# A change to a kernel

A Trainium2 kernel in raw Bass. Each change is traced through the code before it is run; then its result is given, and at the end why.

## The inputs

From the reference program:

~~~python
kernel_name = 'mk_xattn_seq_d2_seqx_r4_b6f3cc'
~~~

The reference program's inputs, by name, type and shape:

~~~text
x: float32 [8, 512, 256]
ctx_1024: float32 [8, 1601, 256]
mask_SxS_fc0: float32 [512, 512]
L0_xattn_wq: float32 [256, 256]
L0_xattn_wk: float32 [256, 256]
L0_xattn_wv: float32 [256, 256]
L0_xattn_wo: float32 [256, 256]
L0_xattn_bo: float32 [256]
L0_xattn_gq: float32 [256]
L0_xattn_gkv: float32 [256]
L1_xattn_attn_ln_w: float32 [256]
L1_xattn_attn_ln_b: float32 [256]
L1_xattn_q_w: float32 [256, 256]
L1_xattn_q_b: float32 [256]
L1_xattn_k_w: float32 [256, 256]
L1_xattn_v_w: float32 [256, 256]
L1_xattn_v_b: float32 [256]
L1_xattn_o_w: float32 [256, 256]
L1_xattn_o_b: float32 [256]
L1_xattn_cross_ln_w: float32 [256]
L1_xattn_cross_ln_b: float32 [256]
L1_xattn_cq_w: float32 [256, 256]
L1_xattn_cq_b: float32 [256]
L1_xattn_ck_w: float32 [256, 256]
L1_xattn_cv_w: float32 [256, 256]
L1_xattn_cv_b: float32 [256]
L1_xattn_co_w: float32 [256, 256]
L1_xattn_co_b: float32 [256]
L1_xattn_mlp_ln_w: float32 [256]
L1_xattn_mlp_ln_b: float32 [256]
L1_xattn_fc1_w: float32 [1024, 256]
L1_xattn_fc1_b: float32 [1024]
L1_xattn_fc2_w: float32 [256, 1024]
L1_xattn_fc2_b: float32 [256]
~~~

## The kernel

This version passes the check below. Parts that the changes do not touch are left out, as marked.

~~~python
from contextlib import ExitStack
import concourse.bass as bass
import concourse.mybir as mybir
P = 128
B, S, D = 8, 512, 256
H, DH = 16, 16
KV = 1601
F = 1024
GH = 4
NG = H // GH
GW = GH * DH
VH = DH + 1
DC = D // P
FC = F // P
NQT = S // P
KVT = -(-KV // P)
SCALE = DH ** -0.5
EPS_RMS, EPS_LN = 1e-6, 1e-5
# ... lines 19 to 25 stand in the diff
NP = 2
FLAT = GH * NG * KV
ROW_NAMES = ["L0_xattn_gq", "L0_xattn_bo", "L1_xattn_v_b", "L1_xattn_o_b",
             "L1_xattn_cv_b", "L1_xattn_co_b", "L1_xattn_fc2_b"]
COL_NAMES = ["L0_xattn_gq", "L0_xattn_gkv", "L1_xattn_attn_ln_w", "L1_xattn_attn_ln_b",
             "L1_xattn_cross_ln_w", "L1_xattn_cross_ln_b", "L1_xattn_mlp_ln_w", "L1_xattn_mlp_ln_b",
             "L1_xattn_q_b", "L1_xattn_cq_b", "L1_xattn_fc1_b"]
# ... lines 33 to 39 left out
class Count:
    def __init__(self, sems, unit=1, start=1):
        self.sems, self.unit = sems, unit
        self.base, self.per = {}, {}
        self.total = [start] * len(sems)
    def plan(self, stage, uses, times=B):
# ... lines 46 to 49 left out
    def sem(self, k):
        return self.sems[k % len(self.sems)]
    def before(self, stage, b, k):
        s = k % len(self.sems)
        fixed = (self.base[stage][s] + k // len(self.sems)) * self.unit
        return self.sems[s], b * (self.per[stage][s] * self.unit) + fixed
    def done(self, stage, b, k):
        sem, value = self.before(stage, b, k)
        return sem, value + self.unit
# ... lines 59 to 66 left out
        self.rows = [min(P, keys - t * P) for t in range(self.KT)]
        self.max_uses = MAX_ROWS * self.NCH
# ... lines 69 to 71 left out
L0, SELF, CROSS = Stage("L0", 0, KV, False), Stage("self", 1, S, True), Stage("cross", 2, KV, False)
STAGES = (L0, SELF, CROSS)
class Body:
    def __init__(self, st, kind, r=0):
        self.st, self.kind, self.r = st, kind, r
# ... lines 77 to 90 left out
        if self.tail_st is not None:
            items = self.tail_st.tail
            if kind == "end":
                at = [0] * len(items)
            elif st.KT > 4:
                at = [n for n in range(1, st.steps) if n % 3 == 1 and not self.small[n]]
            else:
                at = [1, 2, 3, 4, 5, 8, 9, 10, 11, 12, 13, 14, 15]
# ... lines 99 to 127 left out
def build(nc, a, out):
    ctx = ExitStack()
    with ctx:
# ... lines 131 to 133 left out
        def sems(name, n=1, unit=1):
            counts.append(Count([ctx.enter_context(nc.semaphore(f"{name}{i}" if n > 1 else name)) for i in range(n)], unit))
            return counts[-1]
        def sem(name):
            return ctx.enter_context(nc.semaphore(name))
# ... lines 139 to 151 left out
        w_names = ["L0_xattn_wq", "L0_xattn_wk", "L0_xattn_wv", "L0_xattn_wo",
# ... lines 153 to 156 left out
        mask_q = sb("mask_q", [P, NQT, S])
        mask_k = sb("mask_k", [P, S // P, S])
        x_res = sb("x_res", [P, NQT, D])
        x_new = sb("x_new", [P, NQT, D])
        x_hat = sb("x_hat", [P, NQT, D])
# ... lines 162 to 165 left out
        proj = sb("proj", [P, 2, S])
        parts = sb("parts", [P, 2, 3, S], BF16)
        rows = sb("rows", [P, len(ROW_NAMES), D])
        row = {n: rows[:, i] for i, n in enumerate(ROW_NAMES)}
        cols = sb("cols", [P, len(COL_NAMES), DC])
        col = {n: cols[:, i] for i, n in enumerate(COL_NAMES[:-1])}
        fc1_b = sb("fc1_b", [P, FC])
        q_bias = sb("q_bias", [P, 2, DC])
        ident = sb("ident", [P, P])
        ident_b = sb("ident_b", [P, P], BF16)
        neg_half = sb("neg_half", [P, KVT + NQT])
        NTT = KVT + NQT
# ... lines 178 to 180 left out
        rstd = sb("rstd", [P, NTT])
        part_max = sb("part_max", [P, GH * NQT * 4])
        neg_max = sb("neg_max", [P, GH * NQT])
        max_parts = sb("max_parts", [P, MR * GH * NQT], BF16)
        max_rows = sb("max_rows", [MR * GH * NQT, P], BF16)
        junk = sb("junk", [P, MB, S], BF16)
        recip = sb("recip", [P, NQT, GH])
        f32_flat = keys_flat[:, :].bitcast(F32)
        c_tok = f32_flat[:, 0:KVT * D].rearrange("p (t d) -> p t d", t=KVT)
        at = KVT * D
# ... lines 191 to 200 stand in the diff
        o_ps = psum[:, 6]
        small = psum[:, 7]
        def tok(dr, b):
            return dr[bass.ds(b, 1)].rearrange("b (t p) d -> p (b t) d", p=P)
        def staged(t, r=P):
            return v_stage[0:r, :, t, :, 0:DH]
# ... lines 207 to 212 stand in the diff
        ident_made = sem("ident_made")
        bias_made = sem("bias_made")
        consts_set = sem("consts_set")
        norm_step = sems("norm_step")
        rstd_made = sems("rstd_made")
        hat_made = sems("hat_made")
        big_full = sems("bank_full", 8)
        turned = sems("turned")
        proj_made = sems("proj_made", 2)
        rest_step = sems("rest_step", 2)
        rest_made = sems("rest_made", 2)
        parts_made = sems("parts_made", 2)
        parts_stored = sems("parts_stored", 2, 16)
        v_made = sems("v_made")
        v_stored = sems("v_stored", unit=16)
        xn_made = sems("xn_made")
        xn_stored = sems("xn_stored", unit=16)
        N_LOADS = len(K_PARTS) + len(Q_PARTS) + 1
        group_loaded = sems("group_loaded", NG, 16 * N_LOADS)
        max_rows_loaded = sems("max_rows_loaded", NG, 16 * MR)
        ones_set = sem("ones_set")
        s_full = sems("scores_ready", SB)
        masked_done = sems("masked", SB)
        exp_done = sems("exp_done", SB)
        pv_done = sems("weighted_sum_added", NP)
        m_full = sems("max_scores_ready", MB)
# ... lines 239 to 244 stand in the diff
        o_moved = sems("sums_in_sbuf")
        recip_made = sems("reciprocal_made")
        res_loaded = sems("residual_loaded", unit=16)
        res_made = sems("residual_made")
        x_stored = sems("x_stored", unit=16)
# ... lines 250 to 253 left out
        fc_loaded = sem("fc_weights_loaded")
        h_loaded = sems("h_loaded", unit=16)
        f_full = sems("fc_bank_full", 8)
        gelu_done = sems("gelu_done")
        y_made = sems("y_made")
        waited = {"dve": sem("vector_waited"), "sp": sem("sync_waited")}
        with nc.Block() as block:
            @block.sync
            def _(sp):
# ... lines 263 to 271 left out
        plan = [("turn", c, ts) for c in range(DC) for ts in t_groups]
        plan += [("xturn", c, None) for c in range(DC)]
        splits = []
        for n in range(2):
            for o in range(DC):
                for ch in L0.chunks:
                    splits.append((n, o, ch))
                    plan.append(("key", n, (o, ch)))
            plan += [("value", n, ts) for ts in v_pairs]
            if n == 0:
                for o in range(DC):
                    splits.append(("q", o, (0, S)))
# ... lines 284 to 296 stand in the diff
                reader.append((turned, t))
                t += 1
            elif kind == "value":
                reader.append((v_made, v))
                v += 1
            else:
                reader.append((proj_made, u))
                u += 1
        with nc.Block() as block:
            @block.sync
            def _(sp):
                def load_tokens(b):
                    full = (KVT - 1) * P
                    src = a["ctx"][bass.ds(b, 1), 0:full, :].rearrange("b (t p) d -> p (b t) d", p=P)
                    sp.dma_start(c_tok[:, 0:KVT - 1, :], src).then_inc(ctx_loaded.sem(0), 16)
                    rest = a["ctx"][bass.ds(b, 1), full:KV, :].rearrange("b p d -> p (b d)")
                    sp.dma_start(c_tok[0:KV - full, KVT - 1, :], rest).then_inc(ctx_loaded.sem(0), 16)
                    sp.dma_start(x_res[:, :, :], tok(a["x"], b)).then_inc(xin_loaded.sem(0), 16)
                def load_raw(b):
# ... lines 316 to 331 stand in the diff
                        if kind == "xturn" and n == DC - 1:
                            sp.wait_ge(*xn_made.done(A, b, 0))
                            sp.dma_start(tok(x_dram[0], b), x_new[:, :, :]).then_inc(xn_stored.sem(0), 16)
                            if not last:
                                sp.wait_ge(*turned.done(A, b, n_turn - 1))
                                load_tokens(b + 1)
                        if kind in ("key", "query"):
                            sp.wait_ge(*parts_made.done(A, b, u))
                            settle(sp, "sp")
                            j, o, (c0, cw) = splits[u]
                            dst = q_dram[0] if j == "q" else k_dram[kv_jobs[j][0].index]
                            dst = dst[bass.ds(b, 1), :, o * P:(o + 1) * P, c0:c0 + cw].rearrange("b a p t -> p (b a) t")
                            sp.dma_start(dst, parts[:, u % 2, :, 0:cw]).then_inc(parts_stored.sem(u), 16)
                            u += 1
                        if kind == "value" and what is v_pairs[-1]:
                            sp.wait_ge(*v_made.done(A, b, (n + 1) * n_v - 1))
                            dst = v_dram[kv_jobs[n][0].index][bass.ds(b, 1)].rearrange("b g p e -> p (b g) e")
                            sp.dma_start(dst, v_stage[:, :].rearrange("p g t j e -> p g (t j e)")).then_inc(v_stored.sem(0), 16)
                    if not last:
                        sp.wait_ge(*big_full.done(A, b, len(plan) - 1))
                        load_raw(b + 1)
# ... lines 353 to 358 stand in the diff
                    sp.wait_ge(*parts_stored.done(A, B - 1, u))
            @block.gpsimd
            def _(pool):
                nc.gpsimd.memset(ident[:, :], 0.0).then_inc(ident_made, 1)
                nc.gpsimd.memset(ident_b[:, :], 0.0).then_inc(ident_made, 1)
                pool.wait_ge(ident_made, 2)
                for m in (ident, ident_b):
                    nc.gpsimd.affine_select(out=m[:, :], in_=m[:, :], compare_op=ALU.not_equal, fill=1.0, base=0,
                                            pattern=[[-1, P]], channel_multiplier=1).then_inc(ident_made, 1)
# ... lines 368 to 402 stand in the diff
                        last = nc.vector.bn_stats(stats[0:r, t, :], src)
                    last.then_inc(norm_step.sem(0), 1)
                    dve.wait_ge(*norm_step.done(A, b, 0))
                    settle(dve, "dve")
                    for t, src, r in tiles:
                        last = nc.vector.bn_aggr(mean_var[0:r, t, :], stats[0:r, t, :])
                    last.then_inc(norm_step.sem(0), 1)
                    dve.wait_ge(*norm_step.done(A, b, 1))
                    nc.vector.tensor_tensor(spread[:, 0, :], mean_var[:, :, 0], mean_var[:, :, 0], ALU.mult).then_inc(norm_step.sem(0), 1)
# ... lines 412 to 423 stand in the diff
                            cw = splits[u][2][1]
                            f, p = proj[:, u % 2, 0:cw], parts[:, u % 2, :, 0:cw]
                            dve.wait_ge(*proj_made.done(A, b, u))
# ... lines 427 to 432 stand in the diff
                            dve.wait_ge(*big_full.done(A, b, k))
                            if what is v_pairs[0]:
                                dve.wait_ge(*v_stored.before(A, b, n))
                            for i, t in enumerate(what):
                                r = L0.rows[t]
                                dst = staged(t, r)
                                src = by_head(psum[0:r, k % 8, i * D:(i + 1) * D])
                                if bias is None:
                                    last = nc.vector.tensor_copy(dst, src)
                                else:
                                    last = nc.vector.tensor_tensor(dst, src, by_head(bias[0:r]), ALU.add)
# ... lines 444 to 449 stand in the diff
                with act.Fori(0, B) as b:
                    u = 0
                    for k, (kind, n, what) in enumerate(plan):
                        bank = psum[:, k % 8]
                        if kind in ("turn", "xturn"):
                            act.wait_ge(*big_full.done(A, b, k))
                        if kind == "turn":
                            t0, t1 = what[0] * P, min(what[-1] * P + P, KV)
                            nc.scalar.activation(c_norm[:, n, t0:t1], bank[:, 0:t1 - t0], ACT.Copy,
                                                 scale=col["L0_xattn_gkv"][:, n:n + 1]).then_inc(turned.sem(0), 1)
                        if kind == "xturn":
                            nc.scalar.activation(hT[:, n, :], bank[:, :], ACT.Copy,
                                                 scale=col["L0_xattn_gq"][:, n:n + 1]).then_inc(turned.sem(0), 1)
                        if kind in ("key", "query"):
                            cw = splits[u][2][1]
                            act.wait_ge(*big_full.done(A, b, k))
                            act.wait_ge(*parts_stored.before(A, b, u))
                            scale = SCALE if kind == "query" else 1.0
                            nc.scalar.activation(proj[:, u % 2, 0:cw], bank[:, 0:cw], ACT.Copy, scale=scale)
                            nc.scalar.activation(parts[:, u % 2, 0, 0:cw], bank[:, 0:cw], ACT.Copy, scale=scale).then_inc(proj_made.sem(u), 1)
                            u += 1
            @block.tensor
# ... lines 472 to 484 stand in the diff
                        if kind == "turn":
                            pe.wait_ge(*hat_made.done(A, b, what[-1]))
                            for i, t in enumerate(what):
                                r = L0.rows[t]
                                last = nc.tensor.transpose(bank[:, i * P:i * P + r], c_tok[0:r, t, n * P:(n + 1) * P], ident[0:r, 0:r])
                        if kind == "xturn":
                            pe.wait_ge(*hat_made.done(A, b, NTT - 1))
                            for t in range(NQT):
                                last = nc.tensor.transpose(bank[:, t * P:(t + 1) * P], x_hat[:, t, n * P:(n + 1) * P], ident[:, :])
                        if kind == "key" and what == (0, L0.chunks[0]):
                            if n == 0:
                                pe.wait_ge(*turned.done(A, b, DC * len(t_groups) - 1))
                            else:
                                pe.wait_ge(*raw_loaded.done(A, b, 0))
                        if kind == "query" and n == 0:
                            pe.wait_ge(*turned.done(A, b, n_turn - 1))
                        if kind == "key":
                            o, (c0, cw) = what
                            for c in range(DC):
                                last = nc.tensor.matmul(bank[:, 0:cw], kv_jobs[n][1][:, c, o * P:(o + 1) * P],
                                                        kv_jobs[n][3][:, c, c0:c0 + cw], start=c == 0, stop=c == DC - 1)
                        if kind == "query":
                            for c in range(DC):
                                last = nc.tensor.matmul(bank[:, :], w["L0_xattn_wq"][:, c, n * P:(n + 1) * P], hT[:, c, :],
                                                        start=c == 0, stop=c == DC - 1)
                        if kind == "value":
                            for i, t in enumerate(what):
                                r = L0.rows[t]
                                for c in range(DC):
# ... lines 514 to 524 stand in the diff
                            (rest_made, n_split[st.name]), (parts_made, n_split[st.name]), (parts_stored, n_split[st.name]),
                            (v_stored, st is L0)):
                c.plan(st.name, int(uses))
        for c in (small_full, small_free):
            c.plan("start", 1, 1)
            for st in STAGES:
                for kind, times in (("first", 1), ("mid", B - 2), ("last", 1)):
                    c.plan(f"{st.name} {kind}", len(Body(st, kind).order), times)
            c.plan(f"{CROSS.name} end", len(Body(CROSS, "end").order), 1)
        def small_at(count, body, item, done):
            use = body.order.index(item)
# ... lines 536 to 554 left out
        with nc.Block() as block:
            @block.sync
            def _(sp):
                def load_group(st, b, k):
# ... lines 559 to 562 left out
                    loaded = group_loaded.sem(k)
# ... lines 564 to 577 left out
                def stores_done(st, b, all_of_b):
                    at = Count.done if all_of_b else Count.before
# ... lines 580 to 609 left out
                def body(bd):
                    st, KT = bd.st, bd.st.KT
                    if bd.tail_st is not None:
                        sp.wait_ge(*t_step.before(bd.tail_st.name, bd.tail_b, 0))
                        sp.dma_start(x_res[:, :, :], tok(x_dram[bd.tail_st.index], bd.tail_b)).then_inc(res_loaded.sem(0), 16)
                    if bd.kind == "first" and bd.tail_st is not None:
                        stores_done(bd.tail_st, B - 1, False)
                    for i in steps(bd):
                        g, t = divmod(i, KT)
                        to = bd.following(g + 3) if bd.kind != "end" else None
                        if t == 1 and to:
                            if g:
                                sp.wait_ge(*pv_done.done(st.name, bd.b, g * KT - 1))
                            elif bd.kind == "first" and bd.tail_st is not None:
                                sp.wait_ge(*pv_done.done(bd.tail_st.name, B - 1, bd.tail_st.steps - 1))
                            else:
                                sp.wait_ge(*pv_done.before(st.name, bd.b, (st.steps - 1) % NP))
                            if to[0] is not st and g == 1:
                                stores_done(st, B - 2, False)
                            load_group(*to)
                        for kind, item in bd.small[i]:
                            if kind == "tail":
                                store_tail(bd, item)
                            if kind == "max":
# ... lines 634 to 639 stand in the diff
            @block.gpsimd
            def _(pool):
                for g in range(NG):
                    words = keys_flat[PR:PR + MR, g * GH * KV:(g + 1) * GH * KV].bitcast(F32)
                    nc.gpsimd.memset(words, BF16_ONES).then_inc(ones_set, 1)
                pool.wait_ge(ones_set, NG)
                def body(bd):
                    st, b = bd.tail_st, bd.tail_b
                    if st is None:
                        return
                    pool.wait_ge(*res_loaded.done(st.name, b, 0))
                    nc.gpsimd.tensor_tensor(x_res[:, :, :], x_res[:, :, :], out_b[st.name].unsqueeze(1).broadcast_to([P, NQT, D]),
                                            ALU.add).then_inc(res_made.sem(0), 1)
                    pool.wait_ge(*t_step.done(st.name, b, 2))
                    nc.gpsimd.tensor_tensor(rstd[:, 0:NQT], spread[:, 0, 0:NQT], neg_half[:, 0:NQT], ALU.pow).then_inc(t_rstd.sem(0), 1)
                    for u in range(len(tail_splits(st))):
                        pool.wait_ge(*rest_made.done(st.name, b, u))
                        nc.gpsimd.tensor_tensor(parts[:, u % 2, 2, :], proj[:, u % 2, :], parts[:, u % 2, 1, :],
                                                ALU.subtract).then_inc(parts_made.sem(u), 1)
                bodies(pool, body)
            @block.tensor
            def _(pe):
                def group_maxima(to, some):
# ... lines 663 to 668 left out
                    for n in some:
                        r, c = divmod(n, st.NCH)
                        j, qt = divmod(r, NQT)
                        c0, cw = st.chunks[c]
                        use = k * st.max_uses + n
# ... lines 674 to 681 left out
                def scores(st, b, i, heads):
# ... lines 683 to 686 left out
                    for j in heads:
                        use = GH * i + j
# ... lines 689 to 691 left out
                def weighted_sums(st, b, i):
# ... lines 693 to 698 left out
                    for j in range(GH):
                        last = nc.tensor.matmul(o_ps[32 * j:32 * j + VH, :], values[0:r, g, t, j, :],
# ... lines 701 to 740 left out
                def body(bd):
                    for i in steps(bd):
                        to, some = bd.share(i)
                        third = -(-len(some) // 3)
                        if bd.kind != "end":
                            scores(bd.st, bd.b, i, (0, 1))
                            group_maxima(to, some[:third])
                            scores(bd.st, bd.b, i, (2, 3))
                            group_maxima(to, some[third:2 * third])
                        if i:
                            weighted_sums(bd.st, bd.b, i - 1)
                        elif bd.tail_st is not None:
                            weighted_sums(bd.tail_st, bd.tail_b, bd.tail_st.steps - 1)
                        group_maxima(to, some[2 * third:])
                        for kind, item in bd.small[i]:
                            if kind == "tail":
                                tail(bd, item)
                            if kind == "turn":
                                turn_sums(bd, (kind, item), bd.st, bd.b, item)
                            if kind == "max":
                                turn_maxima(bd.following(item), small_at(small_free, bd, (kind, item), False))
                bodies(pe, body)
            @block.scalar
            def _(act):
                def exps(st, b, i, heads):
# ... lines 766 to 768 left out
                    for j in heads:
                        use = GH * i + j
# ... lines 771 to 800 left out
                def body(bd):
                    def tails(items):
                        for kind, item in items:
                            if kind == "tail":
                                tail(bd, item)
                    for i in steps(bd):
                        g, t = divmod(i, bd.st.KT)
                        if bd.kind != "end":
                            exps(bd.st, bd.b, i, (0, 1))
                        if i:
                            tails(bd.small[i - 1][-1:])
                        if bd.kind != "end":
                            exps(bd.st, bd.b, i, (2, 3))
                        if i and t == 0:
                            before = ("turn", g - 2) if g > 1 else ("tail", "turn3")
                            move_sums(bd, bd.st, bd.b, g - 1, before in bd.order and small_at(small_full, bd, before, True))
                        if i == 0 and bd.tail_st is not None:
                            move_sums(bd, bd.tail_st, bd.tail_b, NG - 1, small_full.before(bd.name, bd.r, 0))
                        tails(bd.small[i][:-1])
                    tails(bd.small[i][-1:])
                bodies(act, body)
            @block.vector
            def _(dve):
                def group_maxima(to, some):
                    for n in some:
                        st, b, k = to
                        r, c = divmod(n, st.NCH)
                        c0, cw = st.chunks[c]
                        use = k * st.max_uses + n
                        dve.wait_ge(*m_full.done(st.name, b, use))
# ... lines 831 to 837 left out
                        op.then_inc(m_free.sem(use), 1)
                def split_maxima(to):
                    st, b, k = to
                    end = (k + 1) * st.max_uses
                    for use in range(end - MB, end):
                        dve.wait_ge(*m_free.done(st.name, b, use))
                    n = MAX_ROWS
                    nc.vector.tensor_reduce(neg_max[:, :], part_max[:, 0:st.max_uses].rearrange("p (r c) -> p r c", c=st.NCH),
                                            AX.X, ALU.max, negate=True).then_inc(max_step.sem(0), 1)
# ... lines 847 to 853 stand in the diff
                def add_mask(st, b, i, heads):
                    for j in heads:
                        use = GH * i + j
                        dve.wait_ge(*s_full.done(st.name, b, use))
                        nc.vector.tensor_tensor(s_ps[:, use % SB], s_ps[:, use % SB], mask_k[:, i % st.KT, :],
                                                ALU.add).then_inc(masked_done.sem(use), 1)
                def normalize(bd, item, st, b, g):
                    dve.wait_ge(*small_at(small_full, bd, item, True))
                    v = small[:, :].rearrange("p (t j r) -> p t j r", t=NQT, j=GH)
# ... lines 863 to 865 left out
                    nc.vector.tensor_tensor(dst, v[:, :, :, 0:DH], recip[:, :, :].unsqueeze(3).broadcast_to([P, NQT, GH, DH]),
                                            ALU.mult).then_inc(small_free.sem(0), 1)
                def norm_statistics(bd):
                    st, b = bd.tail_st, bd.tail_b
                    dve.wait_ge(*small_at(small_free, bd, ("tail", "out1"), True))
                    for t in range(NQT):
                        op = nc.vector.bn_stats(stats[:, t, :], x_new[:, t, :])
                    op.then_inc(t_step.sem(0), 1)
                    dve.wait_ge(*t_step.done(st.name, b, 0))
                    settle(dve, "dve")
                    for t in range(NQT):
                        op = nc.vector.bn_aggr(mean_var[:, t, :], stats[:, t, :])
                    op.then_inc(t_step.sem(0), 1)
                    dve.wait_ge(*t_step.done(st.name, b, 1))
                    nc.vector.tensor_scalar(spread[:, 0, 0:NQT], mean_var[:, 0:NQT, 1], EPS_LN, None, ALU.add).then_inc(t_step.sem(0), 1)
                def norm_apply(bd):
                    st, b = bd.tail_st, bd.tail_b
                    dve.wait_ge(*t_rstd.done(st.name, b, 0))
                    for t in range(NQT):
                        nc.vector.tensor_scalar(x_hat[:, t, :], x_new[:, t, :], mean_var[:, t, 0:1], rstd[:, t:t + 1],
                                                ALU.subtract, ALU.mult).then_inc(t_hat.sem(0), 1)
# ... lines 887 to 918 left out
                first = (L0, 0, 0)
# ... lines 920 to 922 left out
                def body(bd):
                    def use_small(items):
                        for kind, item in items:
                            if kind == "tail":
                                tail(bd, item)
                            if kind == "turn":
                                normalize(bd, (kind, item), bd.st, bd.b, item)
                            if kind == "max":
                                move_maxima(small_at(small_full, bd, (kind, item), True))
                    for i in steps(bd):
                        to, some = bd.share(i)
                        third = -(-len(some) // 3)
                        if bd.st.masked and bd.kind != "end":
                            add_mask(bd.st, bd.b, i, (0, 1))
                        group_maxima(to, some[:third])
                        if bd.st.masked and bd.kind != "end":
                            add_mask(bd.st, bd.b, i, (2, 3))
                        if i:
                            use_small(bd.small[i - 1][-1:])
                        if bd.kind != "end" and bd.tail_st is not None and i == bd.step_of(("tail", "out1")) + 2:
                            norm_apply(bd)
                        group_maxima(to, some[third:])
                        if some and some[-1] == to[0].max_uses - 1:
                            split_maxima(to)
                        use_small(bd.small[i][:-1])
                    use_small(bd.small[i][-1:])
                bodies(dve, body)
        M = "mlp"
        N_F = FC + NQT // 2
        for c, uses in ((h_loaded, 1), (res_loaded, 1), (res_made, 1), (x_stored, 1), (f_full, N_F), (gelu_done, FC),
                        (y_made, NQT // 2)):
            c.plan(M, uses)
# ... lines 955 to 962 stand in the diff
                def load_x(b):
                    sp.dma_start(x_res[:, :, :], tok(x_dram[3], b)).then_inc(res_loaded.sem(0), 16)
                load_h(0)
                load_x(0)
                def body(b, last):
                    if not last:
                        sp.wait_ge(*f_full.done(M, b, FC - 1))
                        load_h(b + 1)
                    sp.wait_ge(*y_made.done(M, b, NQT // 2 - 1))
                    sp.dma_start(tok(out, b), x_new[:, :, :]).then_inc(x_stored.sem(0), 16)
                    if not last:
                        load_x(b + 1)
# ... lines 975 to 977 left out
                sp.wait_ge(*x_stored.done(M, B - 1, 0))
            @block.gpsimd
            def _(pool):
# ... lines 981 to 985 left out
            def _(pe):
                pe.wait_ge(fc_loaded, 32)
                with pe.Fori(0, B) as b:
                    pe.wait_ge(*h_loaded.done(M, b, 0))
                    for m in range(FC):
                        pe.wait_ge(*gelu_done.before(M, b, 0))
                        if m < NQT // 2:
                            pe.wait_ge(*y_made.before(M, b, 0))
                        for c in range(DC):
                            last = nc.tensor.matmul(psum[:, m], fc1[:, c, m * P:(m + 1) * P], hT[:, c, :], start=c == 0, stop=c == DC - 1)
                        last.then_inc(f_full.sem(m), 1)
                    for y in range(NQT // 2):
                        pe.wait_ge(*gelu_done.done(M, b, FC - 1))
# ... lines 999 to 1005 stand in the diff
            def _(act):
# ... lines 1007 to 1013 stand in the diff
                    dve.wait_ge(*res_made.done(M, b, 0))
                    dve.wait_ge(*x_stored.before(M, b, 0))
                    for y in range(NQT // 2):
                        dve.wait_ge(*f_full.done(M, b, FC + y))
                        nc.vector.tensor_tensor(x_new[:, 2 * y:2 * y + 2, :], psum[:, y].rearrange("p (t d) -> p t d", t=2),
                                                x_res[:, 2 * y:2 * y + 2, :], ALU.add).then_inc(y_made.sem(0), 1)
_TURNED = [n for n in (
    "L0_xattn_wq", "L0_xattn_wk", "L0_xattn_wv", "L0_xattn_wo", "L1_xattn_q_w", "L1_xattn_k_w", "L1_xattn_v_w",
    "L1_xattn_o_w", "L1_xattn_cq_w", "L1_xattn_ck_w", "L1_xattn_cv_w", "L1_xattn_co_w", "L1_xattn_fc1_w", "L1_xattn_fc2_w")]
# ... lines 1023 to 1050 left out
~~~

## The check

Each version is built for the chip and then run in the instruction-level simulator with its race detector on. The run must end, and the outputs must be finite and agree with the reference within bounds. A version can fail by a data race, a semaphore race, a deadlock, NaN or inf, wrong values, a read of memory that it has not written, or a refusal by the build. The simulator fills memory that was never written with NaN and refuses most reads of bytes that still belong to an earlier tile. The race detector takes semaphore waits and drains, with what follows from them, as order. Queue order serves between TensorE's matmuls and transposes, except in the row-tile case below; on another engine it does not order a compute instruction's write after an earlier compute instruction's read, whatever the distance. It also counts as data races, when nothing orders them, two engines on one PSUM bank and 32-partition quadrant, reads included; two matmuls from different row tiles of one tiling mode into one bank and quadrant; and two Pool instructions in which different Q7 cores both read or both write the same 16 partitions, the cores being counted from each operand's start partition. A wait on an engine's compute instruction covers its earlier compute instructions. Most reads of SBUF or PSUM bytes last written under another tensor's name are refused, padding included.

## Change 1, to the kernel above

~~~diff
--- before.py
+++ after.py
@@ -19,7 +19,7 @@
 K_PARTS = [0, 0, 0, 1, 1, 2]
 Q_PARTS = [0, 1, 2, 0, 1, 0]
 PR = DH * len(K_PARTS)
-MR = 2
+MR = 3
 MAX_ROWS = GH * (S // P)
 SB = 3
 MB = 3
@@ -191,10 +191,9 @@
         c_raw = f32_flat[:, at:at + DC * KV].rearrange("p (c t) -> p c t", c=DC)
         at += DC * KV
         c_norm = f32_flat[:, at:at + DC * KV].rearrange("p (c t) -> p c t", c=DC)
-        fc1 = f32_flat[:, 0:DC * F].rearrange("p (c f) -> p c f", c=DC)
-        fc2 = f32_flat[:, DC * F:DC * F + FC * D].rearrange("p (c d) -> p c d", c=FC)
-        at = DC * F + FC * D
-        h1 = f32_flat[:, at:at + 2 * FC * S // 2].rearrange("p (i c t) -> p i c t", i=1, c=FC)
+        fc1 = mask_q[:, :, :].rearrange("p t k -> p (t k)").rearrange("p (c f) -> p c f", c=DC)
+        fc2 = mask_k[:, :, :].rearrange("p t q -> p (t q)").rearrange("p (c d) -> p c d", c=FC)
+        h1 = f32_flat[:, 0:FC * S].rearrange("p (c t) -> p c t", c=FC)
         psum = ctx.enter_context(nc.psum_tensor("psum", [P, 8, 512], F32))
         s_ps = psum[:, 0:SB]
         m_ps = psum[:, SB:SB + MB]
@@ -207,6 +206,7 @@
         def by_head(ap):
             return ap.rearrange("p (g j d) -> p g j d", g=NG, j=GH)
         constants = sem("constants_loaded")
+        late_constants = sem("late_constants_loaded")
         ctx_loaded = sems("ctx_tokens_loaded", unit=16)
         raw_loaded = sems("ctx_raw_loaded", unit=16)
         xin_loaded = sems("x_loaded", unit=16)
@@ -239,6 +239,8 @@
         m_free = sems("max_taken", MB)
         max_step = sems("max_negated")
         max_first = sems("max_first_part")
+        max_rest = sems("max_rest")
+        max_second = sems("max_second_part")
         max_ready = sems("max_parts_ready")
         small_full = sems("small_bank_full")
         small_free = sems("small_bank_read")
@@ -284,13 +286,18 @@
                     plan.append(("query", o, None))
         n_turn = sum(p[0] in ("turn", "xturn") for p in plan)
         n_v = len(v_pairs)
+        norm_use = len(splits) // 2 + 1
         for c, uses in ((ctx_loaded, 2), (raw_loaded, 1), (xin_loaded, 1), (norm_step, 4), (rstd_made, 1),
                         (hat_made, NTT), (big_full, len(plan)), (turned, n_turn),
                         (proj_made, len(splits)), (rest_step, len(splits)), (rest_made, len(splits)), (parts_made, len(splits)),
                         (parts_stored, len(splits)), (v_made, 2 * n_v), (v_stored, 2), (xn_made, 1), (xn_stored, 1)):
             c.plan("context", uses)
         A = "context"
-        n_const = len(w_names) + len(ROW_NAMES) + len(COL_NAMES) + 2
+        early = [("w", n) for n in ("L0_xattn_wk", "L0_xattn_wv", "L0_xattn_wq", "L1_xattn_ck_w", "L1_xattn_cv_w")]
+        early += [("row", n) for n in ("L0_xattn_gq", "L1_xattn_cv_b")] + [("col", n) for n in ("L0_xattn_gkv", "L0_xattn_gq")]
+        every = [("w", n) for n in w_names] + [("row", n) for n in ROW_NAMES] + [("col", n) for n in COL_NAMES[:-1]]
+        late = [x for x in every if x not in early]
+        n_const, n_late = len(early), len(late) + 3
         reader, u, v, t = [], 0, 0, 0
         for kind, _, _ in plan:
             if kind in ("turn", "xturn"):
@@ -316,16 +323,21 @@
                     src = a["ctx_T"][bass.ds(b, 1)].rearrange("b (c p) t -> p (b c) t", p=P)
                     sp.dma_start(c_raw, src).then_inc(raw_loaded.sem(0), 16)
                 load_tokens(0)
-                for n in w_names:
-                    sp.dma_start(w[n], a[n].rearrange("(c p) o -> p c o", p=P)).then_inc(constants, 16)
-                for n in ROW_NAMES:
-                    sp.dma_start(row[n], a[n].rearrange("(a d) -> a d", a=1).broadcast_to([P, D])).then_inc(constants, 16)
-                for n in COL_NAMES[:-1]:
-                    sp.dma_start(col[n], a[n + "_col"]).then_inc(constants, 16)
-                sp.dma_start(fc1_b[:, :], a["L1_xattn_fc1_b_col"]).then_inc(constants, 16)
-                sp.dma_start(mask_q[:, :, :], a["mask"].rearrange("(t p) k -> p t k", p=P)).then_inc(constants, 16)
-                sp.dma_start(mask_k[:, :, :], a["mask_T"].rearrange("(t p) q -> p t q", p=P)).then_inc(constants, 16)
+                def load_constant(kind, n, loaded):
+                    if kind == "w":
+                        sp.dma_start(w[n], a[n].rearrange("(c p) o -> p c o", p=P)).then_inc(loaded, 16)
+                    if kind == "row":
+                        sp.dma_start(row[n], a[n].rearrange("(a d) -> a d", a=1).broadcast_to([P, D])).then_inc(loaded, 16)
+                    if kind == "col":
+                        sp.dma_start(col[n], a[n + "_col"]).then_inc(loaded, 16)
+                for kind, n in early:
+                    load_constant(kind, n, constants)
                 load_raw(0)
+                for kind, n in late:
+                    load_constant(kind, n, late_constants)
+                sp.dma_start(fc1_b[:, :], a["L1_xattn_fc1_b_col"]).then_inc(late_constants, 16)
+                sp.dma_start(mask_q[:, :, :], a["mask"].rearrange("(t p) k -> p t k", p=P)).then_inc(late_constants, 16)
+                sp.dma_start(mask_k[:, :, :], a["mask_T"].rearrange("(t p) q -> p t q", p=P)).then_inc(late_constants, 16)
                 def stores(b, last):
                     u = 0
                     for kind, n, what in plan:
@@ -353,6 +365,7 @@
                 with sp.Fori(0, B - 1) as b:
                     stores(b, False)
                 stores(B - 1, True)
+                sp.wait_ge(late_constants, 16 * n_late)
                 sp.wait_ge(*xn_stored.done(A, B - 1, 0))
                 sp.wait_ge(*v_stored.done(A, B - 1, 1))
                 for u in (len(splits) - 2, len(splits) - 1):
@@ -368,35 +381,35 @@
                 nc.gpsimd.memset(neg_half[:, :], -0.5).then_inc(consts_set, 1)
                 nc.gpsimd.memset(v_stage[:, :], 1.0).then_inc(consts_set, 1)
                 pool.wait_ge(constants, 16 * n_const)
-                with pool.Fori(0, B) as b:
+                def norm_rstd(b):
                     pool.wait_ge(*norm_step.done(A, b, 3))
                     nc.gpsimd.tensor_tensor(rstd[:, :], spread[:, 1, :], neg_half[:, :], ALU.pow).then_inc(rstd_made.sem(0), 1)
-                    u = 0
-                    for kind, n, _ in plan:
-                        if kind == "xturn" and n == 0:
-                            pool.wait_ge(*hat_made.done(A, b, NTT - 1))
-                            pool.wait_ge(*xn_stored.before(A, b, 0))
-                            nc.gpsimd.tensor_tensor(x_new[:, :, :], x_hat[:, :, :],
-                                                    row["L0_xattn_gq"].unsqueeze(1).broadcast_to([P, NQT, D]),
-                                                    ALU.mult).then_inc(xn_made.sem(0), 1)
-                        if kind in ("key", "query"):
-                            cw = splits[u][2][1]
-                            pool.wait_ge(*rest_made.done(A, b, u))
-                            nc.gpsimd.tensor_tensor(parts[:, u % 2, 2, 0:cw], proj[:, u % 2, 0:cw], parts[:, u % 2, 1, 0:cw],
-                                                    ALU.subtract).then_inc(parts_made.sem(u), 1)
-                            u += 1
+                def body(b, last):
+                    pool.wait_ge(*hat_made.done(A, b, NTT - 1))
+                    pool.wait_ge(*xn_stored.before(A, b, 0))
+                    nc.gpsimd.tensor_tensor(x_new[:, :, :], x_hat[:, :, :], row["L0_xattn_gq"].unsqueeze(1).broadcast_to([P, NQT, D]),
+                                            ALU.mult).then_inc(xn_made.sem(0), 1)
+                    for u in range(len(splits)):
+                        cw = splits[u][2][1]
+                        pool.wait_ge(*rest_made.done(A, b, u))
+                        nc.gpsimd.tensor_tensor(parts[:, u % 2, 2, 0:cw], proj[:, u % 2, 0:cw], parts[:, u % 2, 1, 0:cw],
+                                                ALU.subtract).then_inc(parts_made.sem(u), 1)
+                        if u == norm_use and not last:
+                            norm_rstd(b + 1)
+                pool.wait_ge(consts_set, 2)
+                norm_rstd(0)
+                pool.wait_ge(constants, 16 * n_const)
+                with pool.Fori(0, B - 1) as b:
+                    body(b, False)
+                body(B - 1, True)
             @block.vector
             def _(dve):
                 nc.vector.memset(mean_var[:, :, :], 1.0).then_inc(bias_made, 1)
-                dve.wait_ge(constants, 16 * n_const)
-                for i, n in enumerate(("L1_xattn_q_b", "L1_xattn_cq_b")):
-                    nc.vector.tensor_scalar(q_bias[:, i, :], col[n], SCALE, None, ALU.mult).then_inc(bias_made, 1)
                 nc.vector.memset(o_ps, 0.0).then_inc(bias_made, 1)
-                dve.wait_ge(bias_made, 4)
-                dve.wait_ge(consts_set, 2)
-                with dve.Fori(0, B) as b:
-                    tiles = [(t, c_tok[0:L0.rows[t], t, :], L0.rows[t]) for t in range(KVT)]
-                    tiles += [(KVT + t, x_res[:, t, :], P) for t in range(NQT)]
+                dve.wait_ge(bias_made, 2)
+                tiles = [(t, c_tok[0:L0.rows[t], t, :], L0.rows[t]) for t in range(KVT)]
+                tiles += [(KVT + t, x_res[:, t, :], P) for t in range(NQT)]
+                def norm_statistics(b):
                     dve.wait_ge(*ctx_loaded.done(A, b, 1))
                     dve.wait_ge(*xin_loaded.done(A, b, 0))
                     for t, src, r in tiles:
@@ -412,12 +425,14 @@
                     dve.wait_ge(*norm_step.done(A, b, 2))
                     nc.vector.scalar_tensor_tensor(out=spread[:, 1, :], in0=spread[:, 0, :], scalar=EPS_RMS, in1=mean_var[:, :, 1],
                                                    op0=ALU.add, op1=ALU.add).then_inc(norm_step.sem(0), 1)
+                def norm_apply(b):
                     dve.wait_ge(*rstd_made.done(A, b, 0))
                     dve.wait_ge(*xn_made.before(A, b, 0))
                     dve.wait_ge(*turned.before(A, b, 0))
                     for t, src, r in tiles:
                         dst = src if t < KVT else x_hat[:, t - KVT, :]
                         nc.vector.tensor_scalar(dst, src, rstd[0:r, t:t + 1], None, ALU.mult).then_inc(hat_made.sem(0), 1)
+                def body(b, last_batch):
                     u = 0
                     for k, (kind, n, what) in enumerate(plan):
                         if kind in ("key", "query"):
@@ -427,6 +442,10 @@
                             nc.vector.tensor_tensor(f, f, p[:, 0, :], ALU.subtract).then_inc(rest_step.sem(u), 1)
                             dve.wait_ge(*rest_step.done(A, b, u))
                             nc.vector.tensor_copy(p[:, 1, :], f).then_inc(rest_made.sem(u), 1)
+                            if u == norm_use and not last_batch:
+                                norm_statistics(b + 1)
+                            if u == norm_use + 2 and not last_batch:
+                                norm_apply(b + 1)
                             u += 1
                         if kind == "value":
                             bias = kv_jobs[n][4]
@@ -444,6 +463,17 @@
                                 if i + 1 < len(what):
                                     continue
                                 last.then_inc(v_made.sem(0), 1)
+                norm_statistics(0)
+                norm_apply(0)
+                dve.wait_ge(constants, 16 * n_const)
+                dve.wait_ge(consts_set, 2)
+                with dve.Fori(0, B - 1) as b:
+                    body(b, False)
+                body(B - 1, True)
+                dve.wait_ge(late_constants, 16 * n_late)
+                for i, n in enumerate(("L1_xattn_q_b", "L1_xattn_cq_b")):
+                    nc.vector.tensor_scalar(q_bias[:, i, :], col[n], SCALE, None, ALU.mult).then_inc(bias_made, 1)
+                dve.wait_ge(bias_made, 4)
             @block.scalar
             def _(act):
                 act.wait_ge(constants, 16 * n_const)
@@ -472,13 +502,12 @@
             def _(pe):
                 pe.wait_ge(constants, 16 * n_const)
                 pe.wait_ge(ident_made, 4)
-                with pe.Fori(0, B) as b:
+                def body(b, before):
                     for k, (kind, n, what) in enumerate(plan):
                         bank = psum[:, k % 8]
-                        if k == 0:
-                            pe.wait_ge(*v_made.before(A, b, 0))
-                            pe.wait_ge(*proj_made.before(A, b, 0))
-                            pe.wait_ge(*proj_made.before(A, b, 1))
+                        if k < 8 and before is not None:
+                            signal, use = reader[max(range(k, len(plan), 8))]
+                            pe.wait_ge(*signal.done(A, before, use))
                         if k >= 8:
                             signal, use = reader[k - 8]
                             pe.wait_ge(*signal.done(A, b, use))
@@ -514,11 +543,14 @@
                                     last = nc.tensor.matmul(bank[0:r, i * D:(i + 1) * D], kv_jobs[n][3][:, c, t * P:t * P + r],
                                                             kv_jobs[n][2][:, c, :], start=c == 0, stop=c == DC - 1)
                         last.then_inc(big_full.sem(k), 1)
+                body(0, None)
+                with pe.Fori(0, B - 1) as before:
+                    body(before + 1, before)
         n_split = {"L0": 4, "self": 2, "cross": 0}
         for st in STAGES:
             for c, uses in ((group_loaded, NG), (max_rows_loaded, NG), (s_full, GH * st.steps), (masked_done, GH * st.steps * st.masked),
                             (exp_done, GH * st.steps), (pv_done, st.steps), (m_full, NG * st.max_uses),
-                            (m_free, NG * st.max_uses), (max_step, NG), (max_first, NG), (max_ready, NG),
+                            (m_free, NG * st.max_uses), (max_step, NG), (max_first, NG), (max_rest, NG), (max_second, NG), (max_ready, NG),
                             (o_moved, NG), (recip_made, NG),
                             (res_loaded, 1), (res_made, 1), (x_stored, 1), (t_step, 3), (t_rstd, 1), (t_hat, NQT),
                             (h_stored, st is CROSS), (proj_made, n_split[st.name]), (rest_step, n_split[st.name]),
@@ -634,6 +666,9 @@
                                 load_max_rows(item % NG, small_at(small_free, bd, (kind, item), True))
                     if bd.kind == "first" and bd.tail_st is not None:
                         stores_done(bd.tail_st, B - 1, True)
+                    if bd.kind == "first" and st is CROSS:
+                        sp.dma_start(fc1, a["L1_xattn_fc1_w"].rearrange("(c p) f -> p c f", p=P)).then_inc(fc_loaded, 16)
+                        sp.dma_start(fc2, a["L1_xattn_fc2_w"].rearrange("(c p) d -> p c d", p=P)).then_inc(fc_loaded, 16)
                     if bd.kind == "end":
                         stores_done(CROSS, B - 1, True)
                 bodies(sp, body)
@@ -847,7 +882,12 @@
                     dve.wait_ge(*max_step.done(st.name, b, k))
                     nc.vector.tensor_copy(max_parts[:, 0:n], neg_max[:, :]).then_inc(max_first.sem(0), 1)
                     dve.wait_ge(*max_first.done(st.name, b, k))
-                    nc.vector.tensor_tensor(max_parts[:, n:2 * n], neg_max[:, :], max_parts[:, 0:n], ALU.subtract).then_inc(max_ready.sem(0), 1)
+                    nc.vector.tensor_tensor(neg_max[:, :], neg_max[:, :], max_parts[:, 0:n], ALU.subtract).then_inc(max_rest.sem(0), 1)
+                    dve.wait_ge(*max_rest.done(st.name, b, k))
+                    nc.vector.tensor_copy(max_parts[:, n:2 * n], neg_max[:, :]).then_inc(max_second.sem(0), 1)
+                    dve.wait_ge(*max_second.done(st.name, b, k))
+                    nc.vector.tensor_tensor(max_parts[:, 2 * n:3 * n], neg_max[:, :], max_parts[:, n:2 * n],
+                                            ALU.subtract).then_inc(max_ready.sem(0), 1)
                 def move_maxima(full):
                     dve.wait_ge(*full)
                     nc.vector.tensor_copy(max_rows[:, :], small[0:MR * MAX_ROWS, 0:P]).then_inc(small_free.sem(0), 1)
@@ -955,8 +995,6 @@
         with nc.Block() as block:
             @block.sync
             def _(sp):
-                sp.dma_start(fc1, a["L1_xattn_fc1_w"].rearrange("(c p) f -> p c f", p=P)).then_inc(fc_loaded, 16)
-                sp.dma_start(fc2, a["L1_xattn_fc2_w"].rearrange("(c p) d -> p c d", p=P)).then_inc(fc_loaded, 16)
                 def load_h(b):
                     sp.dma_start(hT[:, :, :].rearrange("p c t -> p (c t)"),
                                  h_dram[bass.ds(b, 1)].rearrange("b p e -> (b p) e")).then_inc(h_loaded.sem(0), 16)
@@ -999,7 +1037,7 @@
                         for i in range(2):
                             t = 2 * y + i
                             for m in range(FC):
-                                last = nc.tensor.matmul(psum[:, y, i * D:(i + 1) * D], h1[:, 0, m, t * P:(t + 1) * P], fc2[:, m, :],
+                                last = nc.tensor.matmul(psum[:, y, i * D:(i + 1) * D], h1[:, m, t * P:(t + 1) * P], fc2[:, m, :],
                                                         start=m == 0, stop=m == FC - 1)
                         last.then_inc(f_full.sem(FC + y), 1)
             @block.scalar
@@ -1007,7 +1045,7 @@
                 with act.Fori(0, B) as b:
                     for m in range(FC):
                         act.wait_ge(*f_full.done(M, b, m))
-                        nc.scalar.activation(h1[:, 0, m, :], psum[:, m], ACT.Gelu, bias=fc1_b[:, m:m + 1]).then_inc(gelu_done.sem(0), 1)
+                        nc.scalar.activation(h1[:, m, :], psum[:, m], ACT.Gelu, bias=fc1_b[:, m:m + 1]).then_inc(gelu_done.sem(0), 1)
             @block.vector
             def _(dve):
                 with dve.Fori(0, B) as b:
~~~

### Trace

1. Hunks in order.
- `MR` 2→3: resizes `max_parts`, `max_rows`, the ones rows and `max_rows_loaded`.
- `fc1`/`fc2` become views of `mask_q`/`mask_k`; `h1` moves to offset 0 of `f32_flat`.
- New semaphores `late_constants`, `max_rest`, `max_second`.
- Constants are split into early and late; `norm_use` is added.
- SP loads early constants, then raw context, then late ones, and waits `late_constants` at the block end.
- Pool gets `norm_rstd(b + 1)` inside `body(b)`.
- DVE runs `norm_statistics`/`norm_apply` one batch ahead; `q_bias` moves to the end.
- PE replaces three waits at k == 0 by one per bank.
- `max_rest` and `max_second` are planned.
- SP loads the fc weights in the first CROSS body, no longer in the MLP block.
- `split_maxima` makes a third part; the MLP indices of `h1` change.

2. `MR`. PR = 16·6 = 96, so the ones rows are partitions 96..98, inside 128. `max_parts` has 3·16 = 48 columns and `max_rows` has 48 partitions, matching `small[0:MR * MAX_ROWS, 0:P]`. The unit of `max_rows_loaded` is 48. The row-loading DMAs and the PE turn are left out, so their use of `MR` is not decided here. SBUF grows by 32 bytes per partition.

3. Three-way split. The reduce writes `neg_max`; after `max_step`, part 0 is copied. After `max_first`, `neg_max` is overwritten in place by the remainder, elementwise at the same address. The copy's read of `neg_max` is finished, because that wait is on the copy itself. `max_rest` orders the second copy after the write, and `max_second` orders the last subtraction. The Trainium skill's VectorE page says the drain does not make a same-engine read-after-write safe; here each of the three reads has its own semaphore. Does the next group's reduce overwrite `neg_max` while the last subtraction reads it? `move_maxima` waits for the PE turn of those parts, which needs `max_ready`. The printed end of the chain is that wait, `dve.wait_ge(*full)`. Both new counters are planned NG per batch and stage, one increment per call.

4. Weight views. `mask_q` has 4·512 = 2048 words and DC·F = 2048; `mask_k` has 2048 and FC·D = 2048. The tensor names stay the same, so the name rule is kept. Can the DMA overwrite a mask still in use? It stands after the steps of the first CROSS body. At g = 0, t = 1, SP waits for `pv_done.done(SELF, B-1, last)`. That PE sum follows exp, which follows `masked_done` of the last SELF tile, so every `mask_k` read is done. The `mask_q` reads for SELF maxima precede those additions on DVE, and a wait on an engine's compute instruction covers its earlier compute instructions. The remaining group maxima belong to CROSS, which is unmasked. The earlier mask DMAs were completed by SP's `late_constants` wait. PE waits `fc_loaded` at 32, which two DMAs supply once.

5. `h1` takes f32 words 0..4095 of 12808. It is written in the MLP block, after the attention block, and the fc weights no longer lie there. Each `h1[:, m, :]` is written by ACT, and PE's second matmuls wait `gelu_done.done(M, b, FC - 1)`. No overlap remains.

6. Constants. Early is 5 + 2 + 2 = 9 DMAs and `n_const` = 9. PE reads wk, wv, wq, ck and cv; ACT reads the gkv and gq columns; Pool reads the gq row; DVE reads the cv_b row. All are in the early list by name. Late has three extra DMAs (`fc1_b` and two masks), matching `+ 3`. DVE waits the full late count before the `q_bias` reads; SP waits it too. The `bias_made` counts are 2 for the memsets, then 4 after `q_bias`.

7. Start. `norm_statistics(0)` needs `ctx_loaded`, `xin_loaded` and the `mean_var` memset (`bias_made` 2). Pool waits `consts_set` 2 before reading `neg_half`. DVE waits `consts_set` only after `norm_apply(0)`, but `v_stage` is written only in body. The PSUM bank 6 memset precedes `hat_made`, which PE awaits before its first transpose.

8. Middle trip. Splits: 8 for n = 0, 2 for the query, 8 for n = 1, so 18; `norm_use` = 10, the first key of n = 1. DVE after `rest_made(10)` starts statistics of b+1. Does SP have those tokens queued? It issues `load_tokens(b + 1)` at the last xturn after `turned`, before any key store, so no cycle with stores. `c_tok` and `x_res` were last read by PE and DVE before `turned`.

9. Pool after part 10 waits `norm_step(b+1, 3)`, produced by DVE without needing Pool. DVE reaches `norm_apply(b + 1)` after split 12. Split 12 needs ACT's proj(12), hence store(10), hence Pool's part 10, which precedes the stall. Pool then makes rstd. No circular wait.

10. Reuse at that trip. `stats` read by the previous `bn_aggr` was awaited through `norm_step`. `spread` read by Pool was awaited through `rstd_made`. `rstd` read by `norm_apply(b)` precedes the awaited DVE step and `hat_made`. `x_hat` is read by Pool and PE in b; `xn_made.before(b+1)` and `turned.before(b+1)` cover both. The same waits keep `hat_made` increments of b+1 behind the b waits of PE and Pool.

11. PE banks. With 13 token tiles in fours and pairs the plan is 8 + 2 + 8 + 7 + 2 + 8 + 7 = 42 uses (the grouping lines are left out; the formula works for any length). k = 0 waits for reader 40, k = 1 for 41, k = 2 for 34 (`proj_made` use 17), k = 3 to 7 for 35 to 39. Each is the last use of its bank, and earlier uses were gated by the k ≥ 8 waits. The removed `v_made` and `proj_made` waits are replaced per bank. Is `c_norm` overwritten early by ACT? ACT waits for `big_full` of b+1, issued after all PE matmuls of b; the TensorE page states that matmuls complete in order.

12. Last trip. DVE `body(B-1, True)` and Pool `body(B-1, True)` skip the prefetch, and SP issues no load; the counts are B each. PE runs 0, then 1..7 by `before + 1`.

13. The riskiest new access is `norm_apply(b + 1)` rewriting `c_tok` and `x_hat` inside batch b; `dve.wait_ge(*turned.before(A, b, 0))` with the `xn_made` wait closes it. Next is the weight load over the masks, closed by `pv_done`. No printed line shows a fault, so a pass is expected, with some risk in the unseen `MR` lines.

Verdict before the run: it passes the check (chance of passing: 88 in 100).

### Result

The version passed the check.

## Why change 1 passed

A near version failed with a data race:

~~~text
RaceCondition: Single-core race (core 0)
READ(neg_half) without proper synchronization with prior op WRITE(neg_half) which is Pool instruction #10, but this READ is only synchronized with Pool instructions through #6.
Prior Instruction I-431 :  PL Memset out=[dt.float32@neg_half_set:[[17, 128], [1, 17]]] mode=Const constant=3204448256  update:S[consts_set]++1
Current Instruction I-435 :  PL TensorTensor wait:S[norm_step]>=5 out=[dt.float32@rstd_set:[[17, 128], [1, 17]]] in=[dt.float32@spread_set+17:[[34, 128], [1, 17]], dt.float32@neg_half_set:[[17, 128], [1, 17]]] op=AluOpType.pow  update:S[rstd_made]++1
~~~

From that version to this one:

~~~diff
--- before.py
+++ after.py
@@ -397,4 +397,5 @@
                         if u == norm_use and not last:
                             norm_rstd(b + 1)
+                pool.wait_ge(consts_set, 2)
                 norm_rstd(0)
                 pool.wait_ge(constants, 16 * n_const)
~~~

The easiest place to break is the first `norm_rstd(0)` on Pool, which reads `neg_half`. Pool fills it with `nc.gpsimd.memset(neg_half[:, :], -0.5).then_inc(consts_set, 1)`. Before the change, DVE ran `dve.wait_ge(consts_set, 2)` ahead of its loop, so the awaited `norm_step` increment carried that order to Pool.

The change moves the DVE wait behind `norm_statistics(0)` and `norm_apply(0)`. The `norm_step` increment therefore no longer implies the memset. Pool's own `pool.wait_ge(consts_set, 2)`, just before `norm_rstd(0)`, takes over: two memsets feed `consts_set`, so 2 covers both.

The near version lacks only that line. Its message names I-431, the memset updating `consts_set`, and I-435, the `pow` waiting only for `S[norm_step]>=5`. The value fits a start of 1 plus four steps. The read was synchronized with Pool only through #6, while the memset is #10.

The deciding rule comes from the message: Pool queue order does not order this read after the write. The GPSIMD page warns of a read of partitions that a different core wrote; here both operands are the same tile, so the page does not settle this pair. Neither version's chip behaviour was run.

The trace in hindsight. The forecast was right. Step 7 decided it: it quotes Pool's wait on `consts_set` before the `neg_half` read and notes that DVE's wait comes only after `norm_apply(0)`.

Step 3 is false in "each of the three reads has its own semaphore": the chain has four dependent instructions, ordered by `max_step`, `max_first`, `max_rest` and `max_second`.

Step 2 left the `MR` DMAs and PE turn open; the pass settles them for the simulator. Step 4 on the `mask_q` reads, step 6 on which engine reads which constant through `kv_jobs`, and steps 8 and 11 on chunks and grouping rested on left-out lines.

To carry over. When a wait is moved later on one engine, check which other engines had received that order through its later increments. Give each that no longer receives it a wait before the first read, even the engine that wrote the bytes, as Pool here, where an explicit drain serves too.
